# A change to a kernel

A Trainium2 kernel in raw Bass. Each change is traced through the code before it is run; then its result is given, and at the end why.

## The inputs

The reference program's inputs, by name, type and shape:

~~~text
L0_attn_x: float32 [16, 512, 128]
L0_attn_Wq: float32 [128, 128]
L0_attn_bq: float32 [128]
L0_attn_Wk: float32 [128, 128]
L0_attn_bk: float32 [128]
L0_attn_Wv: float32 [128, 128]
L0_attn_bv: float32 [128]
L0_attn_Wo: float32 [128, 128]
L0_attn_bo: float32 [128]
L0_ffn_gate_w: float32 [8, 128]
L0_ffn_w1: float32 [8, 512, 128]
L0_ffn_w2: float32 [8, 128, 512]
L0_ffn_w3: float32 [8, 512, 128]
~~~

## The kernel

This version passes the check below. Parts that the changes do not touch are left out, as marked.

~~~python
from contextlib import ExitStack
import numpy as np
import concourse.bass as bass
from concourse import mybir
P = 128
NB, L, D = 16, 512, 128
NH = 16
DK = D // NH
NT = NB * L
QC = L // P
HG = 4
NG = NH // HG
# ... lines 13 to 18 left out
E, F = 8, 512
# ... lines 20 to 31 left out
EPS = 1e-5
# ... lines 33 to 35 left out
def layer(nc, xT, x, wqT, wkT, wvT, woT, bq, bk, bv, bo, gateT, w1T, w3T, w2T, out):
    f32, bf16, i32 = mybir.dt.float32, mybir.dt.bfloat16, mybir.dt.int32
    ALU, ACT, AXX = mybir.AluOpType, mybir.ActivationFunctionType, mybir.AxisListType.X
# ... lines 39 to 46 left out
    with ctx:
        def sb(name, shape, dt=f32):
            return ctx.enter_context(nc.sbuf_tensor(name + "_sb", shape, dt))
        def sem(name):
            return ctx.enter_context(nc.semaphore(name))
# ... lines 52 to 74 left out
        qk_parts = [sb(f"{n}_parts", [P, PARTS, L], bf16) for n in "qk"]
        VE = [sb(f"values{n}", [P, QC, NH, VW]) for n in range(2)]
        notkey0 = sb("notkey0", [P, 1])
        warm = sb("warm", [P, 1])
        rowmax = [sb(f"rowmax{n}", [P, HG * QC]) for n in range(2)]
        negmax = [sb(f"negmax{n}", [HG * QC, P]) for n in range(2)]
        negmax_parts = [sb(f"negmax_parts{n}", [HG * QC, MR, P], bf16) for n in range(2)]
        TN = sb("TN", [P, NG, L // VW, VW])
        recips = sb("recips", [P, 3, NG * QC * HG])
        T1, T2 = (sb(n, [P, NG, L // VW, DK]) for n in ("T1", "T2"))
        attn = sb("attn", [P, L // VW, NG, DK])
        attnT = sb("attnT", [D, L])
# ... lines 87 to 93 stand in the diff
        eoff = sb("eoff", [P, E])
        top = sb("top", [P, 2, QC])
        mags = sb("magnitudes", [P, QC, E])
        rank = sb("rank", [P, QC])
        H = sb("H", [P, 2, QC, E])
        Hs = sb("Hs", [P, QC, E])
        place = sb("place", [P, QC, E])
        dist = sb("dist", [P, 2, QC, E])
        absl = sb("absl", [P, QC, E])
        factor = sb("factor", [P, 2, QC, E])
        kept = sb("kept", [P, 2, QC, E])
# ... lines 105 to 110 stand in the diff
        XE = [sb(f"sent{n}", [P, QC, 2, ROW]) for n in range(2)]
        padrow = sb("padrow", [P, ROW])
        partition = sb("partition", [P, 1])
        tile_no = sb("tile_no", [1, TILES])
        table_words = maxima_sb[1][0:1, :, :].rearrange("p n q -> p (n q)").bitcast(f32)
        table_at = [0]
        def table(words):
            first = table_at[0]
            table_at[0] += words
            return table_words[:, first:table_at[0]]
        expert, row0, woff, tile_step = (table(TILES) for n in range(4))
        cnt, tiles, cum, taken, move, upto, start = (table(E) for n in range(7))
# ... lines 123 to 177 left out
        s_cleared = sem("values_and_rows_cleared")
        s_parts_stored, STORES = [sem(f"{n}_parts_stored") for n in "qk"], (16, 16 * 3)
        s_qk_loaded, UNIT_LOADS = [sem(f"qk_loaded{n}") for n in range(2 * NG)], 16 * 2
        s_maxima_in, MAXIMA_LOADS = [sem(f"maxima_operands_loaded{n}") for n in range(MB)], 16 * 2 * 2
        s_v_step = sem("values_without_key0")
        s_mx_ready, s_mx_done = sem("mx_ready"), sem("mx_done")
        s_m_split, s_m_split_step = sem("m_split"), sem("m_split_step")
        s_m_loaded = [sem(f"m_loaded{n}") for n in range(2)]
        s_ring_ready, s_ring_done = sem("ring_ready"), sem("ring_done")
        s_pv_ready, s_acc_drained = sem("pv_ready"), sem("acc_drained")
        s_norm, s_at = sem("norm_step"), sem("attn_transposed")
# ... lines 189 to 194 stand in the diff
        s_w13, s_w2 = sem("expert_weights_in"), sem("expert_weights_out")
        s_xg = [sem(f"xg_loaded{n}") for n in range(RING)]
        s_xb_in = [sem(f"row_blocks_loaded{n}") for n in range(BRING)]
        s_turned = sem("rows_turned")
        s_up, s_lin, s_silu, s_h = sem("up_ready"), sem("lin_ready"), sem("silu_done"), sem("h_done")
        s_w_copied = sem("tile_weights_copied")
        s_y_ready, s_y = sem("y_ready"), sem("y_drained")
        s_y_out = [sem(f"y_scattered{n}") for n in range(YRING)]
        s_f_in = [sem(f"final_loaded{n}") for n in range(FRING)]
        s_f_step, s_f_rstd, s_f_sum = sem("final_step"), sem("final_rstd"), sem("final_sum")
        s_f_norm = sem("final_norm")
        s_f_stored = [sem(f"final_stored{n}") for n in range(RRING)]
        s_f_vareps = sem("final_vareps")
        UNITS, STEPS = NB * NG, 2 * QC
        PERIODS = range(-2, NB * NG)
        def is_unit(u):
            return 0 <= u < UNITS
        def is_seq(b):
            return 0 <= b < NB
        BEHIND = {(0, 3): ("k1", 2), (1, 3): ("v0", 1), (1, 5): ("v1", 1), (1, 7): ("px", -2),
                  (2, 5): ("wo0", -1), (2, 7): ("wo1", -1), (3, 3): ("q0", 3), (3, 5): ("q1", 3), (3, 7): ("k0", 3)}
# ... lines 216 to 223 stand in the diff
            ring_count += 1
        for p in PERIODS:
            for k in range(STEPS):
                if is_unit(p):
                    ring_at["st", p, 2 * k] = ring_count
                    ring_at["st", p, 2 * k + 1] = ring_count + 1
                    ring_count += 2
                if k == 1 and is_unit(p + 1):
                    ring_at["mT", p + 1] = ring_count
                    ring_count += 1
                if (p, k) in ONCE:
                    ring_at[ONCE[p, k]] = ring_count
                    ring_count += 1
                if p > -2 and (p % NG, k) in BEHIND:
                    name, off = BEHIND[p % NG, k]
                    if is_seq(p // NG + off):
# ... lines 240 to 261 left out
        def score_queries(b, g):
            return q_parts_d[b % 2, :, :, HG * g * L:HG * (g + 1) * L].rearrange("t d q -> (t d) q")\
                .unsqueeze(1).to_broadcast([PARTS * DK, PARTS, HG * L])
# ... lines 265 to 280 left out
            return (s_first_split, 8 - which) if b == 0 else (s_split, split_no(b, which) + 1)
        def halves(t):
            return HALVES if t < FULL else 1
        def rows_in(t):
            return s_xg[t % RING], 16 * (t // RING + 1)
        def blocks_in(t):
            return s_xb_in[t % BRING], 16 * (P // VW) * (t // BRING + 1)
        def blocks(t):
            return XB[t % BRING][:, 0:P * halves(t)]
        def rows_out(t):
            return s_y_out[t % YRING], 16 * sum(halves(n) for n in range(t % YRING, t + 1, YRING))
# ... lines 292 to 298 stand in the diff
            def load_xT(b):
                if is_seq(b - 2):
                    sp.wait_ge(s_ring_ready, ring_at["v1", b - 2] + 1)
                sp.dma_start(xT_sb[b % 2][:, :], xT[:, b * L:(b + 1) * L]).then_inc(s_xT[b % 2], 16)
            load_xT(0)
            sp.dma_start(wk_sb[:, :], wkT).then_inc(s_weights_qk, 16)
            load_xT(1)
            for dst, src in ((wvg_sb[:, 0:D], wvT), (gate_sb[:, :], gateT)):
                sp.dma_start(dst, src).then_inc(s_weights, 16)
            for j in range(HG):
                sp.dma_start(wo_sb[VW * j:VW * (j + 1), :],
                             woT.rearrange("(g j d) n -> j g d n", j=HG, d=DK)[j]).then_inc(s_weights, 16)
            sp.dma_start(bv_sb[:, :], bv.to_broadcast([P, D])).then_inc(s_weights, 16)
            sp.dma_start(bo_sb[:, :], bo.to_broadcast([P, D])).then_inc(s_weights, 16)
            def by_head(planes):
                return planes.rearrange("t d (h q) -> (d h) t q", q=L)
            def load_x(b):
                if is_seq(b - 1):
                    sp.wait_ge(s_ysum, b)
                sp.dma_start(x_sb[:, :, :], x_b[b]).then_inc(s_x, 16)
            def store_parts(b, which):
                sp.wait_ge(*split_done(b, which))
                if is_seq(b - 2):
# ... lines 322 to 387 left out
            for p in PERIODS[1:]:
# ... lines 389 to 391 left out
                if g == 1 and is_seq(b - 1):
                    load_x(b - 1)
                if g == 1 and is_seq(b + 2):
# ... lines 395 to 403 left out
                if UNITS - 2 * NG < p <= UNITS - NG:
                    load_weights(p - 1, s_w13, (W1, w1T), (W3, w3T))
                elif p > UNITS - NG:
# ... lines 407 to 414 left out
            sp.wait_ge(s_pv_ready, UNITS - NG)
            sp.wait_ge(s_mx_ready, QC * UNITS)
# ... lines 417 to 433 left out
            for t in range(TILES + 2):
                if t == 2:
                    load_weights(UNITS - 1, s_w2, (W2, w2T))
# ... lines 437 to 449 left out
            sp.wait_ge(s_pv_ready, UNITS)
# ... lines 451 to 468 left out
        def _(pe):
# ... lines 470 to 511 left out
            def behind(name, b):
# ... lines 513 to 531 left out
                                                start=True, stop=True)
                elif name in ("v0", "v1"):
                    for i in range(QC // 2):
                        c = QC // 2 * int(name[1:]) + i
                        last = nc.tensor.matmul(bank[:, (D + E) * i:(D + E) * (i + 1)], xT_sb[b % 2][:, P * c:P * (c + 1)],
                                                wvg_sb[:, :], start=True, stop=True)
                elif name in ("wo0", "wo1"):
                    pe.wait_ge(s_at, b + 1)
                    if b == 0:
                        pe.wait_ge(s_ring_done, ring_at["gw", 0] + 1)
                    for i in range(QC // 2):
                        c = QC // 2 * int(name[2:]) + i
# ... lines 544 to 550 stand in the diff
                last.then_inc(s_ring_ready, 1)
            pe.wait_ge(s_pool_const, 1)
            spare = ones[:, :].bitcast(bf16)
            for n in range(WARMING[0]):
                nc.tensor.matmul(acc_ps[:, 0, 0:2 * P], spare[:, 0:P], spare[:, :], start=True, stop=True)
            for what in BEFORE:
                behind(*what)
            for n in range(WARMING[1]):
                nc.tensor.matmul(acc_ps[:, 0, 0:2 * P], spare[:, 0:P], spare[:, :], start=True, stop=True)
            for p in PERIODS:
                b, g = divmod(p, NG)
                for k in range(STEPS):
# ... lines 563 to 582 left out
                    if p > -2 and (g, k) in BEHIND:
                        name, off = BEHIND[g, k]
                        if is_seq(b + off):
# ... lines 586 to 625 left out
            def beside(t, place):
                if t == 0:
                    for c in (0, 1) if place == 0 else (2, 3):
                        values(UNITS - 1, c)
                if (t, place) in TAIL_RING:
                    behind(*TAIL_RING[t, place])
            pe.wait_ge(s_mx_done, QC * UNITS)
# ... lines 633 to 653 left out
        def _(act):
# ... lines 655 to 673 left out
            def behind(name, b):
# ... lines 675 to 678 left out
                if name in ("q0", "q1", "k0", "k1"):
# ... lines 680 to 682 left out
                    done = nc.scalar.activation(full[which][:, half(name)], bank[:, 0:L // 2], ACT.Identity,
                                                bias=(bq_sb, bk_sb)[which][:, 0:1])
                elif name == "gc":
                    nc.scalar.activation(wvg_sb[:, D:D + E], bank[:, 0:E], ACT.Copy)
                    done = nc.scalar.activation(ysum[:, 0:2, :], bank[:, P:3 * P].rearrange("p (n d) -> p n d", n=2), ACT.Copy)
                elif name == "gw":
                    nc.scalar.activation(wog_sb[:, D:D + E], bank[:, 0:E], ACT.Copy)
                    done = nc.scalar.activation(bog_sb[:, :], bank[:, E:2 * E], ACT.Copy)
                elif name in ("v0", "v1"):
                    chunks = slice(QC // 2 * int(name[1:]), QC // 2 * (int(name[1:]) + 1))
# ... lines 693 to 699 left out
                    nc.scalar.activation(xgate[b % 3][:, chunks, :], rows[:, :, D:D + E], ACT.Copy)
                    done = nc.scalar.activation(VE[b % 2][:, chunks, :, DK:2 * DK],
                                                rows[:, :, 0:D].rearrange("p c (h d) -> p c h d", h=NH), ACT.Copy)
                elif name in ("wo0", "wo1"):
                    chunks = slice(QC // 2 * int(name[2:]), QC // 2 * (int(name[2:]) + 1))
# ... lines 705 to 707 left out
                    done = nc.scalar.activation(attn_out[:, chunks, :], bank[:, 0:QC // 2 * (D + E)]
                                                .rearrange("p (c d) -> p c d", c=QC // 2), ACT.Copy)
                elif name == "px":
                    done = nc.scalar.activation(prefix[:, :, :, :], bank[:, 0:2 * QC * E]
                                                .rearrange("p (s c e) -> p s c e", s=2, c=QC), ACT.Copy)
                done.then_inc(s_ring_done, 1)
            def magnitudes(b):
                act.wait_ge(s_logits, b + 1)
                if b > 0:
                    act.wait_ge(s_rt, RT * b)
                nc.scalar.activation(mags[:, :, :], LL[:, 0, :, :], ACT.Abs).then_inc(s_mags, 1)
            def routing_exp(b):
                act.wait_ge(s_rt, RT * b + 8)
# ... lines 721 to 727 stand in the diff
                if t >= 2:
                    act.wait_ge(s_lin, 2 * (t - 1))
                if t == FIRST:
                    act.wait_ge(s_tab_done, 3)
                expert = act.value_load(woff_i[0:1, t:t + 1], min_val=0, max_val=(E - 1) * F)
                for to, held in ((W1T, W1), (W3T, W3)):
                    nc.scalar.activation(to[t % 2], held[:, bass.ds(expert, F)], ACT.Copy, scale=2.0)\
                      .then_inc(s_w_copied, 1)
            for what in BEFORE:
                behind(*what)
            act.wait_ge(*first_stored(0))
            for r in range(2):
                nc.scalar.dma_start(maxima_rows(QM, 0, r), maxima_queries(0)).then_inc(maxima_in(0)[0], 16)
            for p in PERIODS:
                b, g = divmod(p, NG)
                for k in range(STEPS):
# ... lines 744 to 750 left out
                    if p > -2 and (g, k) in BEHIND:
                        name, off = BEHIND[g, k]
                        if is_seq(b + off):
                            behind(name, b + off)
                    if g == 0 and k % 2 == 1 and is_seq(b - 2):
                        normed_rows(b - 2, k // 2)
                    if (g, k) == (0, 2) and is_seq(b - 2):
                        magnitudes(b - 2)
                    if (g, k) == (0, 6) and is_seq(b - 2):
                        routing_exp(b - 2)
                    if (p, k) == (UNITS - 1, 5):
# ... lines 762 to 765 left out
            for t in range(TILES):
# ... lines 767 to 772 left out
                if t == 0:
                    act.wait_ge(s_pv_ready, UNITS - 1)
# ... lines 775 to 783 left out
                for place in range(2):
                    if (t, place) in TAIL_RING:
                        behind(*TAIL_RING[t, place])
# ... lines 787 to 796 left out
        def _(dve):
# ... lines 798 to 800 left out
            def lead(which):
# ... lines 802 to 805 left out
                V.tensor_tensor(exact[:, :], exact[:, :], parts[:, 0, :], ALU.subtract).then_inc(s_first_split, 1)
                dve.wait_ge(s_first_split, n + 2)
                V.tensor_copy(parts[:, 1, :], exact[:, :]).then_inc(s_first_split, 1)
            def rest(which):
                exact, parts = full[which], qk_parts[which]
                dve.wait_ge(s_first_split, 6 + (which == 0))
                V.tensor_tensor(parts[:, 2, :], exact[:, :], parts[:, 1, :], ALU.subtract).then_inc(s_first_split, 1)
# ... lines 813 to 817 left out
            def maxima(u, c):
# ... lines 819 to 822 left out
                V.tensor_reduce(rowmax[u % 2][:, :].rearrange("p (j c) -> p j c", c=QC)[:, :, c], mx_ps[:, :, :], axis=AXX,
                                op=ALU.max, negate=True).then_inc(s_mx_done, 1)
            def sums_by_query(u):
                b, g = divmod(u, NG)
                if g == 0 and b > 0:
                    dve.wait_ge(s_norm, NORM * (b - 1) + 7)
# ... lines 829 to 831 left out
            def second_sums(b):
                dve.wait_ge(s_acc_drained, NG * (b + 1))
                dve.wait_ge(s_norm, NORM * b)
                V.scalar_tensor_tensor(out=recips[:, 1, :], in0=SUMS[:, :, 2 * DK], scalar=1e-9, in1=SUMS[:, :, 2 * DK + 1],
                                       op0=ALU.mult, op1=ALU.max).then_inc(s_norm, 1)
            def reciprocals(b):
                dve.wait_ge(s_norm, NORM * b + 2)
                V.reciprocal(recips[:, 0, :], recips[:, 0, :]).then_inc(s_norm, 1)
            def attn_to_rows(b):
                dve.wait_ge(s_norm, NORM * (b + 1))
                if b > 0:
                    dve.wait_ge(s_ring_ready, ring_at["wo1", b - 1] + 1)
# ... lines 844 to 857 stand in the diff
                return x.unsqueeze(2).to_broadcast([P, QC, E])
            def per_choice(x):
                return x.unsqueeze(1).to_broadcast([P, 2, QC, E])
            def route(rb, step):
                par = rb % 2
                def rt(n):
                    dve.wait_ge(s_rt, RT * rb + n)
                if step in (0, 6):
                    if step == 0:
                        dve.wait_ge(s_logits, rb + 1)
                    rt(step)
                    s = step // 6
                    done = V.tensor_reduce(top[:, s, :], LL[:, s, :, :], axis=AXX, op=ALU.max)
                elif step in (1, 7):
                    rt(step)
                    s = step // 6
                    done = V.scalar_tensor_tensor(out=dist[:, s, :, :], in0=LL[:, s, :, :], scalar=-1.0,
                                                  in1=per_chunk(top[:, s, :]), op0=ALU.mult, op1=ALU.add)
                elif step in (2, 8):
                    rt(step)
                    done = V.scalar_tensor_tensor(out=absl[:, :, :], in0=dist[:, step // 6, :, :], scalar=0.0,
                                                  in1=rev[:, :, :], op0=ALU.is_equal, op1=ALU.mult)
                elif step in (3, 9):
                    rt(step)
                    done = V.tensor_reduce(rank[:, :], absl[:, :, :], axis=AXX, op=ALU.max)
                elif step in (4, 10):
                    rt(step)
                    done = V.tensor_tensor(H1 if step == 4 else H2, absl[:, :, :], per_chunk(rank[:, :]), ALU.is_equal)
                elif step == 5:
# ... lines 887 to 923 stand in the diff
                step_of_tab[0] += 1
                ins.then_inc(s_tab, 1)
                dve.wait_ge(s_tab, step_of_tab[0])
            def whole_tiles(n, rows):
                tb(V.tensor_copy(tabi[:, :], n))
                tb(V.tensor_scalar(tabi[:, :], tabi[:, :], rows.bit_length() - 1, None, ALU.logical_shift_right))
                tb(V.tensor_copy(tiles, tabi[:, :]))
            def running_sum():
                of, into = padded[:, 0, :], padded[:, 1, :]
                tb(V.tensor_copy(of[:, E:2 * E], tiles))
                for shift in (1, 2):
                    tb(V.tensor_tensor(into[:, E:2 * E], of[:, E:2 * E], of[:, E - shift:2 * E - shift], ALU.add))
                    of, into = into, of
                tb(V.tensor_tensor(cum, of[:, E:2 * E], of[:, E - 4:2 * E - 4], ALU.add))
            def tile_places(first, last):
                ge, gn = tile_by_expert(first, last)
                which = slice(first, last)
                def by_tile(x):
                    return x.unsqueeze(1).to_broadcast([1, last - first, E])
                tb(V.tensor_scalar(move, tiles, -1.0, None, ALU.mult))
                tb(V.tensor_tensor(move, move, start, ALU.subtract))
                tb(V.tensor_tensor(move[:, 0:E - 1], move[:, 0:E - 1], start[:, 1:E], ALU.add))
                tb(V.tensor_tensor(ge, tile_no[:, 0:last - first].unsqueeze(2).to_broadcast([1, last - first, E]),
                                   by_tile(cum), ALU.is_ge))
                tb(V.tensor_reduce(expert[:, which], ge, axis=AXX, op=ALU.add))
            def tile_steps(first, last):
                ge, gn = tile_by_expert(first, last)
                no = tile_step[:, 0:last - first]
                tb(V.tensor_tensor(gn, ge, move.unsqueeze(1).to_broadcast([1, last - first, E]), ALU.mult))
                tb(V.tensor_reduce(no, gn, axis=AXX, op=ALU.add))
            def tile_rows(first, last, rows):
                which = slice(first, last)
                no = tile_step[:, 0:last - first]
                tb(V.tensor_tensor(no, tile_no[:, 0:last - first], no, ALU.add))
                tb(V.tensor_tensor(no, no, start[:, 0:1].to_broadcast([1, last - first]), ALU.add))
                tb(V.tensor_scalar(row0[:, which], expert[:, which], float(REGION), None, ALU.mult))
                tb(V.scalar_tensor_tensor(out=row0[:, which], in0=no, scalar=float(rows), in1=row0[:, which],
                                          op0=ALU.mult, op1=ALU.add))
                tb(V.tensor_copy(row0_i[:, which], row0[:, which]))
                tb(V.tensor_scalar(woff[:, which], expert[:, which], float(E - 1), float(F), ALU.min, ALU.mult))
                V.tensor_copy(woff_i[:, which], woff[:, which]).then_inc(s_tab_done, 1)
            def take(n):
                tb(V.tensor_scalar(upto, cum, float(n), None, ALU.min))
                tb(V.tensor_tensor(upto[:, 1:E], upto[:, 1:E], cum[:, 0:E - 1], ALU.subtract))
                tb(V.tensor_scalar(upto, upto, 0.0, None, ALU.max))
                tb(V.tensor_tensor(taken, taken, upto, ALU.add))
            def first_tables():
                dve.wait_ge(*stored(NB - 1, 0))
                dve.wait_ge(s_offs, OFFS * ROUTED + 1)
# ... lines 973 to 975 left out
                tb(V.tensor_tensor(cnt, offs[0:1, 0, :], eoff[0:1, :], ALU.subtract))
                whole_tiles(cnt, TK)
                running_sum()
                tile_places(0, FIRST)
            def full_by_expert():
                tb(V.tensor_tensor(cnt, offs[0:1, QC, :], eoff[0:1, :], ALU.subtract))
                whole_tiles(cnt, TK)
                tb(V.tensor_tensor(tiles, tiles, taken, ALU.subtract))
                tb(V.tensor_copy(start, taken))
                running_sum()
            def rest_by_expert():
                tb(V.tensor_scalar_add(cnt, cnt, float(P - 1)))
                whole_tiles(cnt, P)
# ... lines 989 to 995 stand in the diff
                    if k == 0 and is_unit(p - 2):
                        sums_by_query(p - 2)
                    if k % 2 == 0 and is_unit(p + 2):
                        maxima(p + 2, k // 2)
                    if is_seq(b - 1):
                        if (g, k) == (1, 0):
                            second_sums(b - 1)
                        elif (g, k) == (1, 2):
                            reciprocals(b - 1)
                        elif (g, k) == (2, 2):
# ... lines 1006 to 1014 stand in the diff
                    if is_seq(b - 2) and (g, k) in ROUTE and (p, k) not in LAST_ROUTES:
                        for step in ROUTE[g, k]:
                            route(b - 2, step)
                    if (g, k) == (3, 0) and is_seq(b - 1):
                        ln_stats(b - 1, range(0, 2))
                    if (p, k) == (UNITS - 2, 2):
                        first_tables()
                    if (p, k) == (UNITS - 1, 6):
                        for at in LAST_ROUTES:
                            for step in ROUTE[at[0] % NG, at[1]]:
                                route(NB - 3, step)
                        take(FIRST)
            def tail(t):
                if t == 0:
                    for step in range(0, 9):
                        route(NB - 2, step)
                    sums_by_query(UNITS - 2)
# ... lines 1032 to 1055 stand in the diff
                elif t == 22:
                    full_by_expert()
                elif t == 24:
                    tile_places(FIRST, FULL)
                    tile_steps(FIRST, FULL)
                elif t == 26:
                    tile_rows(FIRST, FULL, TK)
                elif t == 28:
                    take(FULL - FIRST)
                elif t == 30:
                    rest_by_expert()
                elif t == 32:
# ... lines 1068 to 1079 left out
            for t in range(TILES + 1):
# ... lines 1081 to 1086 left out
                if is_tile(t - 1):
# ... lines 1088 to 1091 left out
                    for w in range(halves(t - 1)):
                        at = TK * ((t - 1) % 2) + D * w
                        row = XG[(t - 1) % RING][:, w, :]
                        last = V.scalar_tensor_tensor(out=YO[(t - 1) % YRING][:, w, :], in0=y_ps[:, at:at + D],
                                                      scalar=row[:, D + 1:D + 2], in1=row[:, 0:D],
                                                      op0=ALU.mult, op1=ALU.add)
                    last.then_inc(s_y, 1)
                if is_tile(t):
                    dve.wait_ge(s_silu, t + 1)
                    n = P * halves(t)
                    for s in range(2):
                        part = slice(FC // 2 * s, FC // 2 * (s + 1))
                        dve.wait_ge(s_lin, 2 * t + s + 1)
                        V.tensor_tensor(HH[t % 2][:, part, 0:n], lin_ps[:, part, 0:n], SG[t % 2][:, part, 0:n], ALU.mult)\
                         .then_inc(s_h, 1)
            for b in range(NB):
# ... lines 1108 to 1115 left out
                for c in range(QC):
                    dve.wait_ge(s_f_step, 2 * QC * b + c + 1)
                    V.bn_aggr(f_meanvar[:, n, c, :], f_stats[:, n, c, :]).then_inc(s_f_step, 1)
                dve.wait_ge(s_f_step, 2 * QC * (b + 1))
                V.tensor_scalar(f_vareps[:, n, :], f_meanvar[:, n, :, 1], EPS, None, ALU.add)\
                 .then_inc(s_f_vareps, 1)
        @block.gpsimd
        def _(pool):
# ... lines 1124 to 1134 left out
            cst(G.tensor_scalar(centre[:, :], ident[:, :], -1.0 / D, 2.0, ALU.add, ALU.mult))
# ... lines 1136 to 1140 left out
            cst(G.tensor_scalar(eoff[:, :], eoff[:, :], 64.0, None, ALU.mult))
# ... lines 1142 to 1151 left out
            def split_negmax(u):
# ... lines 1153 to 1157 left out
                G.tensor_tensor(negmax_parts[u % 2][:, 1, :], negmax[u % 2][:, :], negmax_parts[u % 2][:, 0, :],
                                ALU.subtract).then_inc(s_m_split, 1)
            def split_lead(b, which):
# ... lines 1161 to 1168 left out
                G.tensor_tensor(exact[:, :], exact[:, :], parts[:, 0, :], ALU.subtract).then_inc(s_split_step, 1)
            def split_rest(b, which):
# ... lines 1171 to 1175 left out
                G.tensor_tensor(parts[:, 2, :], exact[:, :], parts[:, 1, :], ALU.subtract).then_inc(s_split, 1)
            def values_with_bias(b):
# ... lines 1178 to 1181 left out
                G.tensor_tensor(VEb[:, :, :, 0:DK], VEb[:, :, :, DK:2 * DK],
                                bv_sb[:, :].rearrange("p (h d) -> p h d", h=NH).unsqueeze(1)
                                           .to_broadcast([P, QC, NH, DK]), ALU.add).then_inc(s_v_step, 1)
            def values_without_key0(b):
                VEb = VE[b % 2]
                pool.wait_ge(s_v_step, 3 * b + 1)
                G.tensor_scalar(VEb[:, 0, :, DK:2 * DK], VEb[:, 0, :, 0:DK], notkey0[:, 0:1], None,
                                ALU.mult).then_inc(s_v_step, 1)
# ... lines 1190 to 1195 left out
            def per_head(n):
                return recips[:, n, :].unsqueeze(2).to_broadcast([P, NG * L // VW, DK])
            def product_of_sums(b):
                pool.wait_ge(s_norm, NORM * b + 1)
                G.tensor_tensor(product, second, z, ALU.mult).then_inc(s_norm, 1)
            def normalise_second(b):
                pool.wait_ge(s_norm, NORM * b + 3)
                G.tensor_tensor(inverse2, product, z, ALU.mult).then_inc(s_norm, 1)
                pool.wait_ge(s_norm, NORM * b + 4)
                G.tensor_tensor(product, product, second, ALU.mult).then_inc(s_norm, 1)
                G.tensor_tensor(by_head(T2), SUMS[:, :, DK:2 * DK], per_head(2), ALU.mult).then_inc(s_norm, 1)
            def normalise_first(b):
                pool.wait_ge(s_norm, NORM * b + 6)
                G.tensor_tensor(by_head(T1), SUMS[:, :, 0:DK], per_head(0), ALU.mult).then_inc(s_norm, 1)
            def normalised_sum(b):
                pool.wait_ge(s_norm, NORM * b + 7)
                if b > 0:
                    pool.wait_ge(s_at, b)
                G.tensor_tensor(attn[:, :, :, :].rearrange("p c g d -> p g c d"), T1[:, :, :, :], T2[:, :, :, :],
                                ALU.add).then_inc(s_norm, 1)
            def add_bo(b):
# ... lines 1217 to 1219 left out
                G.tensor_tensor(x_sb[:, :, :], x_sb[:, :, :],
                                bo_sb[:, :].unsqueeze(1).to_broadcast([P, QC, D]), ALU.add).then_inc(s_xb, 1)
            def residual(b):
                pool.wait_ge(s_ring_done, ring_at["wo1", b] + 1)
                if b > 0:
                    pool.wait_ge(s_logits, b)
                G.tensor_tensor(pregate[:, :, :], attn_out[:, :, D:D + E], xgate[b % 3][:, :, :], ALU.add)\
                 .then_inc(s_pre, 1)
                pool.wait_ge(s_xb, b + 1)
                if b > 0:
                    pool.wait_ge(s_sent_step, SENT_STEPS * b)
                G.tensor_tensor(ysum[:, :, :], attn_out[:, :, 0:D], x_sb[:, :, :], ALU.add).then_inc(s_ysum, 1)
            def inverse_deviation(b):
                pool.wait_ge(s_ln, LN * (b + 1))
                if b > 0:
# ... lines 1235 to 1256 stand in the diff
                G.tensor_copy(second, first).then_inc(s_sent_step, 1)
                G.tensor_copy(XE[b % 2][:, :, :, D].bitcast(i32).rearrange("p c s -> p s c"), dest[:, :, :])\
                 .then_inc(s_sent_step, 1)
                pool.wait_ge(s_sent_step, SENT_STEPS * b + QC + 2)
# ... lines 1261 to 1268 stand in the diff
                    pool.wait_ge(s_offs, OFFS * b)
                G.tensor_copy(offs[:, 0, :], offs[:, QC, :] if b > 0 else eoff[:, :]).then_inc(s_offs, 1)
# ... lines 1271 to 1276 stand in the diff
                for c in chunks:
                    G.indirect_dma_start(rows_d, bass.IndirectOffsetOnAxis(ap=pos[b % 2][:, s, c:c + 1], axis=0),
                                         XE[b % 2][:, c, s, :], None).then_inc(s_scattered, 16)
            def store_spare_rows():
                r = E * REGION
                G.dma_start(rows_d[r:r + E * TK, :].rearrange("(e p) w -> p e w", p=P),
                            padrow[:, :].unsqueeze(1).to_broadcast([P, E * HALVES, ROW])).then_inc(s_scattered, 16)
            def clear(n):
                cst(G.memset(VE[n][:, :, :, :], 0.0))
                cst(G.memset(VE[n][:, :, :, 2 * DK:2 * DK + 2], 1.0))
                cst(G.tensor_scalar(VE[n][:, 0, :, 2 * DK + 1], VE[n][:, 0, :, 2 * DK + 1], notkey0[:, 0:1],
                                    None, ALU.mult))
                G.memset(XE[n][:, :, :, :], 0.0).then_inc(s_cleared, 1)
            def beside_reduction(p, w):
                if is_unit(p + 2):
                    pool.wait_ge(s_mx_ready, QC * (p + 2) + w + 1)
            def chunk(n):
                return n // QC, range(n % QC, n % QC + 1)
            def scatter_chunk(b, n):
                if is_seq(b):
# ... lines 1297 to 1304 left out
            beside_reduction(-1, 1)
# ... lines 1306 to 1308 left out
            for p in PERIODS[2:]:
# ... lines 1310 to 1312 left out
                if g == 0:
                    beside_reduction(p, 0)
                    if is_seq(b + 2):
                        split_lead(b + 2, 0)
                    beside_reduction(p, 1)
# ... lines 1318 to 1320 left out
                    beside_reduction(p, 2)
                    if is_seq(b + 2):
                        split_rest(b + 2, 0)
                    beside_reduction(p, 3)
                    if is_seq(b + 2):
                        split_lead(b + 2, 1)
                    scatter_chunk(b - 3, 1)
                elif g == 1:
                    beside_reduction(p, 0)
                    if is_seq(b - 2):
                        finish_sent(b - 2)
                    scatter_chunk(b - 3, 2)
                    beside_reduction(p, 1)
                    if is_unit(p + 1):
                        split_negmax(p + 1)
                    if is_seq(b - 1):
                        product_of_sums(b - 1)
                    scatter_chunk(b - 3, 3)
                    beside_reduction(p, 2)
# ... lines 1340 to 1345 stand in the diff
                elif g == 2:
                    beside_reduction(p, 0)
                    if is_seq(b - 1):
                        normalised_sum(b - 1)
                    scatter_chunk(b - 3, 5)
                    beside_reduction(p, 1)
                    if is_unit(p + 1):
                        split_negmax(p + 1)
                    if is_seq(b - 2):
                        count_rows(b - 2)
                    beside_reduction(p, 2)
                    if is_seq(b + 2):
                        split_rest(b + 2, 1)
                    scatter_chunk(b - 3, 6)
                    beside_reduction(p, 3)
                    if is_seq(b - 1):
                        add_bo(b - 1)
                    scatter_chunk(b - 3, 7)
                else:
                    beside_reduction(p, 0)
                    if is_seq(b - 1):
                        residual(b - 1)
                    beside_reduction(p, 1)
                    if is_unit(p + 1):
                        split_negmax(p + 1)
                    if is_seq(b + 1):
                        values_with_bias(b + 1)
# ... lines 1373 to 1379 stand in the diff
                        for s in range(2):
# ... lines 1381 to 1386 stand in the diff
                    product_of_sums(b)
                    normalise_second(b)
                    normalise_first(b)
                    normalised_sum(b)
                elif t == 2:
                    count_rows(b - 1)
                elif t == 4:
                    finish_sent(b - 1)
                elif t == 5:
                    residual(b)
                elif t == 7:
# ... lines 1398 to 1406 left out
            for t in range(TILES):
                tail(t)
                pool.wait_ge(s_y, t + 1)
                for w in range(halves(t)):
                    G.indirect_dma_start(y_d, bass.IndirectOffsetOnAxis(
                        ap=XG[t % RING][:, w, D:D + 1].bitcast(i32), axis=0), YO[t % YRING][:, w, :], None,
                        bounds_check=2 * NT - 1, oob_is_err=False).then_inc(s_y_out[t % YRING], 16)
            for b in range(NB):
# ... lines 1415 to 1418 left out
                G.tensor_scalar(f_negmean[:, n, :], f_meanvar[:, n, :, 0], -1.0, None, ALU.mult).then_inc(s_f_rstd, 1)
# ... lines 1420 to 1422 left out
                G.tensor_tensor(f_shift[:, n, :], f_negmean[:, n, :], f_rstd[:, n, :], ALU.mult).then_inc(s_f_rstd, 1)
# ... lines 1424 to 1453 left out
~~~

## The check

Each version is built for the chip and then run in the instruction-level simulator with its race detector on. The run must end, and the outputs must be finite and agree with the reference within bounds. A version can fail by a data race, a semaphore race, a deadlock, NaN or inf, wrong values, a read of memory that it has not written, or a refusal by the build. The simulator fills memory that was never written with NaN and refuses most reads of bytes that still belong to an earlier tile. The race detector takes semaphore waits and drains, with what follows from them, as order. Queue order serves between TensorE's matmuls and transposes, except in the row-tile case below; on another engine it does not order a compute instruction's write after an earlier compute instruction's read, whatever the distance. It also counts as data races, when nothing orders them, two engines on one PSUM bank and 32-partition quadrant, reads included; two matmuls from different row tiles of one tiling mode into one bank and quadrant; and two Pool instructions in which different Q7 cores both read or both write the same 16 partitions, the cores being counted from each operand's start partition. A wait on an engine's compute instruction covers its earlier compute instructions. Most reads of SBUF or PSUM bytes last written under another tensor's name are refused, padding included.

## Change 1, to the kernel above

~~~diff
--- before.py
+++ after.py
@@ -87,7 +87,7 @@
         attn_out = sb("attn_out", [P, QC, D + E])
         ysum = sb("ysum", [P, QC, D])
         stats = sb("stats", [P, QC, 6])
-        meanvar = sb("meanvar", [P, QC, 2])
+        twice_mean, twice_var, apart, apart2 = (sb(n, [P, QC]) for n in ("twice_mean", "twice_var", "apart", "apart2"))
         minushalf, rstd, shift = (sb(n, [P, QC]) for n in ("minushalf", "rstd", "shift"))
         LL = sb("logits", [P, 2, QC, E])
         rev = sb("rev", [P, QC, E])
@@ -105,6 +105,7 @@
         expd = sb("expd", [P, 2, QC, E])
         wsum = sb("wsum", [P, 2, QC])
         prefix = sb("prefix", [P, 2, QC, E])
+        placed = sb("placed", [P, 2, QC, E])
         offs = sb("offs", [P, QC + 1, E])
         pos = [sb(f"pos{n}", [P, 2, QC], i32) for n in range(2)]
         dest = sb("dest", [P, 2, QC])
@@ -189,6 +190,8 @@
         s_xb, s_ysum = sem("x_plus_bo"), sem("residual_sum")
         s_ln, s_rstd = sem("ln_step"), sem("rstd_done")
         s_rt, s_expd, s_offs = sem("route_step"), sem("expd_done"), sem("offsets_step")
+        s_chosen = sem("chosen_halves_added")
+        s_place, s_places = sem("place_added"), sem("places_by_choice")
         s_sent_step, s_scattered = sem("sent_x"), sem("scattered")
         s_tab, s_tab_done = sem("table_step"), sem("table_done")
         s_ends, s_pad = sem("expert_ends"), sem("padding_stored")
@@ -216,8 +219,8 @@
         BEFORE = (("q0", 0), ("q1", 0), ("k0", 0), ("k1", 0))
         ONCE = {(-2, 1): ("gc", 0), (-2, 2): ("gw", 0), (-2, 3): ("v0", 0), (-2, 4): ("v1", 0), (-2, 5): ("q0", 1),
                 (-2, 6): ("q1", 1), (-2, 7): ("k0", 1), (-1, 0): ("k1", 1)}
-        ROUTE = {(0, 0): range(0, 3), (0, 2): range(3, 6), (0, 4): range(6, 9), (1, 0): range(9, 10), (1, 4): range(10, 13),
-                 (2, 0): range(13, 16), (2, 4): range(16, 19), (3, 0): range(19, 20)}
+        ROUTE = {(0, 0): range(0, 3), (0, 2): range(3, 6), (0, 4): range(6, 9), (1, 0): range(9, 10), (1, 4): range(10, 12),
+                 (2, 0): range(12, 14), (2, 4): range(14, 16), (3, 4): range(16, 17)}
         ring_at, ring_count = {}, 0
         for what in BEFORE:
             ring_at[what] = ring_count
@@ -292,7 +295,7 @@
         def is_tile(t):
             return 0 <= t < TILES
         SPARE, SENT = 16, 16 * 2 * QC
-        NORM, LN, RT, SENT_STEPS, OFFS = 8, 2 * QC, 20, QC + 3, QC + 1
+        NORM, LN, RSTD, RT, SENT_STEPS, OFFS = 8, QC, 9, 17, QC + 3, QC + 1
         block = ctx.enter_context(nc.Block())
         @block.sync
         def _(sp):
@@ -544,7 +547,7 @@
                         last = nc.tensor.matmul(bank[:, (D + E) * i:(D + E) * (i + 1)], attnT[:, P * c:P * (c + 1)],
                                                 wog_sb[:, :], start=True, stop=True)
                 elif name == "px":
-                    pe.wait_ge(s_rt, RT * b + 12)
+                    pe.wait_ge(s_chosen, b + 1)
                     nc.tensor.matmul(bank[:, 0:QC * E], upper[:, :], Hs[:, :, :], start=True, stop=True)
                     last = nc.tensor.matmul(bank[:, QC * E:2 * QC * E], ones[:, :], Hs[:, :, :],
                                             start=True, stop=True)
@@ -721,7 +724,7 @@
                 nc.scalar.activation(expd[:, :, :, :], dist[:, :, :, :], ACT.Exp, scale=-1.0).then_inc(s_expd, 1)
             def normed_rows(b, c):
                 if c == 0:
-                    act.wait_ge(s_rstd, 4 * (b + 1))
+                    act.wait_ge(s_rstd, RSTD * (b + 1))
                 nc.scalar.activation(XE[b % 2][:, c, 0, 0:D], ysum[:, c, :], ACT.Identity, scale=rstd[:, c:c + 1],
                                      bias=shift[:, c:c + 1]).then_inc(s_sent_step, 1)
             def copy_weights(t):
@@ -844,14 +847,10 @@
                 V.transpose(attnT[:, :], attn[:, :, :, :].rearrange("p c g d -> p (c g d)")).then_inc(s_at, 1)
             def ln_stats(b, chunks):
                 dve.wait_ge(s_ysum, b + 1)
+                if b > 0:
+                    dve.wait_ge(s_rstd, RSTD * (b - 1) + 3)
                 for c in chunks:
                     V.bn_stats(stats[:, c, :], ysum[:, c, :]).then_inc(s_ln, 1)
-            def ln_moments(b, chunks):
-                if b > 0:
-                    dve.wait_ge(s_rstd, 4 * b)
-                for c in chunks:
-                    dve.wait_ge(s_ln, LN * b + c + QC)
-                    V.bn_aggr(meanvar[:, c, :], stats[:, c, :]).then_inc(s_ln, 1)
             H1, H2 = H[:, 0, :, :], H[:, 1, :, :]
             L1, L2 = LL[:, 0, :, :], LL[:, 1, :, :]
             def per_chunk(x):
@@ -887,37 +886,28 @@
                     rt(step)
                     done = V.scalar_tensor_tensor(out=L2, in0=H1, scalar=-BIG, in1=L1, op0=ALU.mult, op1=ALU.add)
                 elif step == 11:
-                    rt(step)
-                    done = V.tensor_tensor(Hs[:, :, :], H1, H2, ALU.add)
-                elif step == 12:
                     dve.wait_ge(s_mags, rb + 1)
                     done = V.tensor_tensor(factor[:, :, :, :], per_choice(mags[:, :, :]),
                                            top[:, :, :].unsqueeze(3).to_broadcast([P, 2, QC, E]), ALU.max)
-                elif step == 13:
+                elif step == 12:
                     rt(step)
                     done = V.scalar_tensor_tensor(out=kept[:, :, :, :], in0=factor[:, :, :, :], scalar=JITTER2,
                                                   in1=dist[:, :, :, :], op0=ALU.mult, op1=ALU.is_ge)
-                elif step == 14:
+                elif step == 13:
                     rt(step)
                     dve.wait_ge(s_expd, rb + 1)
                     done = V.tensor_tensor(factor[:, :, :, :], kept[:, :, :, :], expd[:, :, :, :], ALU.mult)
-                elif step == 15:
+                elif step == 14:
                     rt(step)
                     done = V.tensor_reduce(wsum[:, :, :], factor[:, :, :, :], axis=AXX, op=ALU.add)
-                elif step == 16:
+                elif step == 15:
                     rt(step)
                     if is_seq(rb - 2):
                         dve.wait_ge(s_scattered, SPARE + SENT * (rb - 1))
                     done = V.reciprocal(XE[par][:, :, :, D + 1].rearrange("p c s -> p s c"), wsum[:, :, :])
-                elif step == 17:
-                    dve.wait_ge(s_offs, OFFS * (rb + 1))
-                    done = V.tensor_tensor(place[:, :, :], prefix[:, 0, :, :], offs[:, 0:QC, :], ALU.add)
-                elif step == 18:
-                    rt(step)
-                    done = V.tensor_tensor(factor[:, :, :, :], H[:, :, :, :], per_choice(place[:, :, :]), ALU.mult)
-                elif step == 19:
-                    rt(step)
-                    done = V.tensor_reduce(pos[par][:, :, :], factor[:, :, :, :], axis=AXX, op=ALU.max)
+                elif step == 16:
+                    dve.wait_ge(s_places, rb + 1)
+                    done = V.tensor_reduce(pos[par][:, :, :], placed[:, :, :, :], axis=AXX, op=ALU.max)
                 done.then_inc(s_rt, 1)
             step_of_tab = [0]
             def tb(ins):
@@ -989,7 +979,7 @@
                 tb(V.tensor_scalar(start, taken, float(HALVES), None, ALU.mult))
                 tb(V.tensor_tensor(tiles, tiles, start, ALU.subtract))
                 running_sum()
-            LAST_ROUTES = ((UNITS - 2, 4), (UNITS - 1, 0))
+            LAST_ROUTES = ((UNITS - 2, 4), (UNITS - 1, 4))
             for p in PERIODS:
                 b, g = divmod(p, NG)
                 for k in range(STEPS):
@@ -1006,9 +996,6 @@
                             attn_to_rows(b - 1)
                         elif (g, k) == (3, 2):
                             ln_stats(b - 1, range(2, 4))
-                            ln_moments(b - 1, range(0, 1))
-                        elif (g, k) == (3, 4):
-                            ln_moments(b - 1, range(1, 4))
                     if (p, k) == (UNITS - 1, 0):
                         tile_steps(0, FIRST)
                         tile_rows(0, FIRST, TK)
@@ -1032,24 +1019,22 @@
                 elif t == 1:
                     sums_by_query(UNITS - 1)
                     second_sums(NB - 1)
-                    for step in range(9, 14):
+                    for step in range(9, 13):
                         route(NB - 2, step)
                 elif t == 2:
                     reciprocals(NB - 1)
-                    for step in range(14, 17):
+                    for step in range(13, 16):
                         route(NB - 2, step)
                 elif t == 4:
-                    for step in range(17, 20):
-                        route(NB - 2, step)
+                    route(NB - 2, 16)
                     attn_to_rows(NB - 1)
                 elif t == 7:
                     ln_stats(NB - 1, range(QC))
-                    ln_moments(NB - 1, range(QC))
                 elif t in (12, 13):
-                    for step in range(0, 8) if t == 12 else range(8, 14):
+                    for step in range(0, 8) if t == 12 else range(8, 13):
                         route(NB - 1, step)
                 elif t in (15, 19):
-                    for step in range(14, 17) if t == 15 else range(17, 20):
+                    for step in range(13, 16) if t == 15 else range(16, 17):
                         route(NB - 1, step)
                 elif t == 20:
                     V.tensor_copy(end_i[:, :], offs[0:1, QC, :]).then_inc(s_ends, 1)
@@ -1235,22 +1220,30 @@
                     pool.wait_ge(s_sent_step, SENT_STEPS * (b - 1) + QC)
                 if b >= 2:
                     pool.wait_ge(s_scattered, SPARE + SENT * (b - 1))
-                G.tensor_scalar(rstd[:, :], meanvar[:, :, 1], EPS, 4.0, ALU.add, ALU.mult).then_inc(s_rstd, 1)
-                pool.wait_ge(s_rstd, 4 * b + 1)
+                n = RSTD * b
+                G.tensor_tensor(twice_mean[:, :], stats[:, :, 1], stats[:, :, 4], ALU.add).then_inc(s_rstd, 1)
+                G.tensor_tensor(twice_var[:, :], stats[:, :, 2], stats[:, :, 5], ALU.add).then_inc(s_rstd, 1)
+                G.tensor_tensor(apart[:, :], stats[:, :, 1], stats[:, :, 4], ALU.subtract).then_inc(s_rstd, 1)
+                pool.wait_ge(s_rstd, n + 3)
+                G.tensor_scalar(twice_var[:, :], twice_var[:, :], 4.0 / D, 4.0 * EPS, ALU.mult, ALU.add).then_inc(s_rstd, 1)
+                G.tensor_tensor(apart2[:, :], apart[:, :], apart[:, :], ALU.mult).then_inc(s_rstd, 1)
+                pool.wait_ge(s_rstd, n + 5)
+                G.tensor_tensor(rstd[:, :], twice_var[:, :], apart2[:, :], ALU.add).then_inc(s_rstd, 1)
+                pool.wait_ge(s_rstd, n + 6)
                 pool.wait_ge(s_pre, 2 * b + 1)
                 G.tensor_tensor(pregate[:, :, :], pregate[:, :, :],
                                 bog_sb[:, :].unsqueeze(1).to_broadcast([P, QC, E]), ALU.add).then_inc(s_pre, 1)
                 G.tensor_tensor(rstd[:, :], rstd[:, :], minushalf[:, :], ALU.pow).then_inc(s_rstd, 1)
-                pool.wait_ge(s_rstd, 4 * b + 2)
+                pool.wait_ge(s_rstd, n + 7)
                 pool.wait_ge(s_pre, 2 * b + 2)
                 if b > 0:
                     pool.wait_ge(s_rt, RT * b)
                     pool.wait_ge(s_mags, b)
                 G.tensor_tensor(LL[:, 0, :, :], pregate[:, :, :],
                                 rstd[:, :].unsqueeze(2).to_broadcast([P, QC, E]), ALU.mult).then_inc(s_logits, 1)
-                G.tensor_tensor(shift[:, :], meanvar[:, :, 0], rstd[:, :], ALU.mult).then_inc(s_rstd, 1)
-                pool.wait_ge(s_rstd, 4 * b + 3)
-                G.tensor_scalar(shift[:, :], shift[:, :], -1.0, None, ALU.mult).then_inc(s_rstd, 1)
+                G.tensor_tensor(shift[:, :], twice_mean[:, :], rstd[:, :], ALU.mult).then_inc(s_rstd, 1)
+                pool.wait_ge(s_rstd, n + 8)
+                G.tensor_scalar(shift[:, :], shift[:, :], -0.5, None, ALU.mult).then_inc(s_rstd, 1)
             def finish_sent(b):
                 first, second = XE[b % 2][:, :, 0, 0:D], XE[b % 2][:, :, 1, 0:D]
                 pool.wait_ge(s_sent_step, SENT_STEPS * b + QC)
@@ -1261,8 +1254,6 @@
                 G.tensor_scalar(dest[:, :, :], dest[:, :, :], float(L), None, ALU.add).then_inc(s_sent_step, 1)
             def count_rows(b):
                 pool.wait_ge(s_ring_done, ring_at["px", b] + 1)
-                if b > 0:
-                    pool.wait_ge(s_rt, RT * (b - 1) + 18)
                 if b == ROUTED + 1:
                     pool.wait_ge(s_tab_done, 1)
                 if b > 0:
@@ -1271,6 +1262,15 @@
                 for c in range(QC):
                     pool.wait_ge(s_offs, OFFS * b + 1 + c)
                     G.tensor_tensor(offs[:, c + 1, :], offs[:, c, :], prefix[:, 1, c, :], ALU.add).then_inc(s_offs, 1)
+                pool.wait_ge(s_offs, OFFS * (b + 1))
+                G.tensor_tensor(place[:, :, :], prefix[:, 0, :, :], offs[:, 0:QC, :], ALU.add).then_inc(s_place, 1)
+                pool.wait_ge(s_place, b + 1)
+                pool.wait_ge(s_rt, RT * b + 11)
+                G.tensor_tensor(placed[:, :, :, :], H[:, :, :, :], place[:, :, :].unsqueeze(1).to_broadcast([P, 2, QC, E]),
+                                ALU.mult).then_inc(s_places, 1)
+            def chosen(b):
+                pool.wait_ge(s_rt, RT * b + 11)
+                G.tensor_tensor(Hs[:, :, :], H[:, 0, :, :], H[:, 1, :, :], ALU.add).then_inc(s_chosen, 1)
             def scatter(b, s, chunks=range(QC)):
                 pool.wait_ge(s_rt, RT * (b + 1))
                 pool.wait_ge(s_sent_step, SENT_STEPS * (b + 1))
@@ -1340,6 +1340,8 @@
                     if is_seq(b - 1):
                         normalise_second(b - 1)
                     beside_reduction(p, 3)
+                    if is_seq(b - 2):
+                        chosen(b - 2)
                     if is_seq(b - 1):
                         normalise_first(b - 1)
                     scatter_chunk(b - 3, 4)
@@ -1373,7 +1375,6 @@
                     beside_reduction(p, 2)
                     if is_seq(b + 1):
                         values_without_key0(b + 1)
-                    beside_reduction(p, 3)
                     if is_seq(b - 1):
                         inverse_deviation(b - 1)
                     if b == NB - 1:
@@ -1381,6 +1382,8 @@
                             scatter(b - 2, s)
             def tail(t):
                 b = NB - 1
+                if t in (0, 12):
+                    chosen(NB - 2 if t == 0 else b)
                 if t == 0:
                     add_bo(b)
                 elif t == 1:
~~~

### Trace

1. The hunks in order.
- `meanvar` becomes `twice_mean`, `twice_var`, `apart`, `apart2`, each [128,4] fp32. `placed` [128,2,4,8] is added (256 bytes per partition).
- Semaphores `s_chosen`, `s_place`, `s_places` are added.
- `ROUTE` is renumbered to steps 0..16. `LN` goes 8 to 4, `RSTD` is 9, `RT` goes 20 to 17.
- PE `px` waits on `s_chosen`. ACT `normed_rows` waits on `RSTD * (b + 1)`.
- `ln_moments` is removed, and `ln_stats` gains a wait.
- `route` loses the Hs, place and placed steps, and 16 waits on `s_places`. `LAST_ROUTES` and the DVE tail follow.
- Pool `inverse_deviation` is rewritten. `count_rows` loses one wait and gains two products. `chosen` is new, called in g==1 and in tails 0 and 12. One `beside_reduction(p, 3)` goes.

2. Does the statistics arithmetic hold? With D=128 the even and odd halves hold 64 each. If fields 1 and 4 are means and 2 and 5 are sums of squared deviations, variance is (M2e+M2o)/128 + ((me-mo)/2)^2. Four times that plus 4·EPS is `4.0 / D` times the sum, plus `4.0 * EPS`, plus `apart2`. The old code formed (var+EPS)·4, the same quantity. Shift was -mean·rstd; now it is `-0.5` times twice_mean·rstd. The Trainium skill does not say what the statistics fields hold, so that reading is an assumption; only rounding would change under it.

3. `s_rstd` per sequence: three sums (3), scaling (4), square (5), sum (6), `pow` (7), shift product (8), `-0.5` (9). The waits n+3, n+5, n+6, n+7, n+8 match their producers, and ACT waits on 9(b+1). For b=15, n=135 and ACT waits for 144.

4. Is `stats` overwritten while Pool reads it? `ln_stats(b)` waits `RSTD * (b - 1) + 3`: for b=1, 3; for b=15, 129. All three readers of the previous sequence have then completed. In the other direction Pool waits `s_ln >= LN * (b + 1)`, 4 for b=0 and 64 for b=15, and each sequence makes exactly four `bn_stats`.

5. Pool reuse, where queue order does not protect a write after a read. `twice_mean` is last read by increment 8, and Pool waits n+8. `apart` and `twice_var` are read by increments 5 and 6, both waited on. `apart2` is read by increment 6. `rstd` is read by the LL product, which precedes increment 8, so that wait covers it; ACT's reads are covered by `s_sent_step` at `SENT_STEPS * (b - 1) + QC`. `shift` is covered by the same wait.

6. Route numbering. Step 4 writes H1, 5 writes L2, 6 to 9 work on the second choice and 10 writes H2, so `s_rt` is 17b+11 once H is complete. `chosen` and `placed` both wait for that. Then come 11 factor, 12 kept, 13 product, 14 wsum, 15 reciprocal, 16 pos: 17 increments. ROUTE covers 0-2, 3-5, 6-8, 9, 10-11, 12-13, 14-15, 16. Tails: 0-8, 9-12, 13-15, 16 for sequence 14; 0-7, 8-12, 13-15, 16 for 15. None is missed or repeated. `LAST_ROUTES` points at (2,4) and (3,4), both keys present, giving 14-16 for sequence 13.

7. Step 11 has no `rt(step)`. Does it race? It reads `top`, written by 0 and 6, and step 7 waited for 6. It writes `factor`, whose last reader is now step 14 of the previous sequence; step 15 waited `rt(15)`. Step 13 overwrites `factor` after `rt(13)`. `mags` comes through `s_mags`. Step 16 omits `rt(16)` too, but touches only `placed` and `pos`; the old scatter's hold on `pos` was taken at step 15 through `s_scattered`.

8. Is `H` overwritten before Pool reads it? Step 4 of b+1 follows step 16 of b, which waits `s_places >= b+1`. That increment is on the `placed` product, and Pool's earlier `chosen(b)` is covered by it. Closed.

9. `Hs` is written by `chosen(b)` while PE may read the old one. Pool's `count_rows(b-1)` waited on `ring_at["px", b - 1] + 1`, raised by ACT after PE's px matmuls. Pool reaches `chosen(b)` after that, the tails included.

10. `count_rows` lost `s_rt, RT * (b - 1) + 18`, which guarded `offs` against DVE. The reader is now Pool's own `place(b-1)` add. Is it complete before `offs[:, 0, :]` is rewritten? Pool waits for px(b), px(b) waited for `s_chosen >= b+1`, and `chosen(b)` lies after that add on Pool; the wait covers the earlier instruction. The same chain orders the `place` overwrite after the old `placed` product. The new `placed` write follows `s_rt >= 17b+11`, beyond step 16 of b-1 (17b).

11. ACT rewrites `prefix` in px(b+1). Its readers, the `offs` adds and the `place` add of b, precede `chosen(b+1)` on Pool, which gates PE and through it ACT. DVE's later `offs[0:1, QC, :]` reads at t 20 and 22 follow step 16's `s_places` wait, which follows all `offs` adds. The early table read keeps `s_offs, OFFS * ROUTED + 1` and the `s_tab_done` guard.

12. Can the main loop stall? In g=1, `chosen(b-2)` needs DVE k=4 and PE's px comes at k=7. The preceding `beside_reduction(p, 3)` needs mx chunk 3 of p+2, whose PE line is left out. `normalise_second` needs `reciprocals` at k=2. Step 16 at (3,4) needs `count_rows` from g=2. In g=3 Pool's `inverse_deviation(b-1)` now awaits DVE k=4 through `s_rt >= 17(b-1)`, while `ln_stats` needs `residual`, which is ahead of it. In the last period the missing steps run at (UNITS-1,6), and nothing printed there waits for that call.

13. Does the removed `beside_reduction(p, 3)` carry data order? It waits on `s_mx_ready` only. The next period begins with `beside_reduction(p, 0)` for a higher count, and `inverse_deviation` has its own waits on `s_ln`, `s_pre`, `s_rt` and `s_mags`. No printed access relied on it.

14. Tail. Pool tail 0 waits for sequence 14's step 10, issued in DVE tail 1, whose `second_sums` waits only on `s_acc_drained` and `s_norm`, raised earlier. Pool tail 12 waits for step 10 in DVE tail 13; Pool has scattered tiles 0..11, enough for the YO ring to reach 12. `count_rows(14)` at Pool tail 2 needs y(1), drained at DVE t=2, before DVE tail 4 wants `s_places`. `TAIL_RING` and the late Pool tail are left out; px there already depended on DVE tails 1 and 13, so only Pool's hop is new.

15. Legality. The new Pool instructions use SBUF fp32 operands starting at partition 0, so core splits agree. Every new buffer is written by Pool before its first read. The growth is about 300 bytes, and three semaphores join a count that cannot be formed here.

16. No fault found. The riskiest new access is the rewrite of `offs` and `place` without the DVE wait, closed by `pe.wait_ge(s_chosen, b + 1)` followed by Pool's `s_ring_done` wait. Residual risk lies in the omitted tail placement and the statistics format. The forecast is a pass.

Verdict before the run: it passes the check (chance of passing: 84 in 100).

### Result

The version passed the check. It also gave the right result on a Trainium2 chip.

## Why change 1 passed

A near version deadlocked:

~~~text
DeadlockException: Deadlock detected!
simulate(): machine quiescent with 6 timeline(s) still parked — deadlock:
  Core 0: DVE waits for PL, PL waits for DVE.
  Core 0: DVE is stuck at I-20105 (EventSemaphore, just before kernel.py:852): residual_sum (Sem147) is 14 and must be >= 15. PL I-23982 (TensorTensor, kernel.py:1215) would add 1, but comes 11 instructions after I-23964, where PL is stuck; 1 more instruction would add to it.
  Core 0: PL is stuck at I-23964 (TensorTensor, kernel.py:1268): route_step (Sem150) is 235 and must be >= 236. DVE I-20113 (TensorReduce, kernel.py:901) would add 1, but comes 6 instructions after I-20105, where DVE is stuck; 36 more instructions would add to it.
[cut]
~~~

From that version to this one:

~~~diff
--- before.py
+++ after.py
@@ -106,4 +106,5 @@
         wsum = sb("wsum", [P, 2, QC])
         prefix = sb("prefix", [P, 2, QC, E])
+        placed = sb("placed", [P, 2, QC, E])
         offs = sb("offs", [P, QC + 1, E])
         pos = [sb(f"pos{n}", [P, 2, QC], i32) for n in range(2)]
@@ -907,5 +908,5 @@
                 elif step == 16:
                     dve.wait_ge(s_places, rb + 1)
-                    done = V.tensor_reduce(pos[par][:, :, :], factor[:, :, :, :], axis=AXX, op=ALU.max)
+                    done = V.tensor_reduce(pos[par][:, :, :], placed[:, :, :, :], axis=AXX, op=ALU.max)
                 done.then_inc(s_rt, 1)
             step_of_tab = [0]
@@ -1265,6 +1266,6 @@
                 G.tensor_tensor(place[:, :, :], prefix[:, 0, :, :], offs[:, 0:QC, :], ALU.add).then_inc(s_place, 1)
                 pool.wait_ge(s_place, b + 1)
-                pool.wait_ge(s_rt, RT * b + 15)
-                G.tensor_tensor(factor[:, :, :, :], H[:, :, :, :], place[:, :, :].unsqueeze(1).to_broadcast([P, 2, QC, E]),
+                pool.wait_ge(s_rt, RT * b + 11)
+                G.tensor_tensor(placed[:, :, :, :], H[:, :, :, :], place[:, :, :].unsqueeze(1).to_broadcast([P, 2, QC, E]),
                                 ALU.mult).then_inc(s_places, 1)
             def chosen(b):
~~~

The fragile place is the last use of `count_rows` in the main loop, for sequence 13. `LAST_ROUTES` holds steps 14, 15 and 16 of that sequence back to `(UNITS - 1, 6)`, while Pool reaches `count_rows(13)` in period `UNITS - 2`. The line that keeps it safe is `pool.wait_ge(s_rt, RT * b + 11)`: 17·13 + 11 = 232, met once step 10 has written H2. Step 10 runs at `(1, 4)`, which is not deferred.

The near version wrote the product into `factor`, whose last reader is step 14, so it had to wait for `RT * b + 15` = 236. The message shows `route_step` at 235, exactly steps 0 to 13 done. The missing increment belongs to DVE I-20113, a TensorReduce, which is step 14. DVE was parked earlier, at I-20105, on `residual_sum` 14 against 15: `ln_stats(14)` waits for `residual(14)`, which Pool issues after I-23964. Each engine waited for something behind the other's wait.

A buffer of its own, `placed`, removes the tie to step 14. It is rewritten for b only after `s_rt` reaches 17b + 11, beyond step 16 of b-1, which read it. The rule comes from the code, and the message shows the cycle: a wait may name only a step that its producer issues without needing this engine's later work.

The trace in hindsight. The forecast was right. Step 6 found that H is complete at 17b+11 and which steps `LAST_ROUTES` defers; step 10 closed the reuse of `placed`. Step 12 is false in "nothing printed there waits for that call". In period `UNITS - 1` Pool waits for 17·14 = 238 in `inverse_deviation(14)` and again in `scatter(13, s)`, and only the deferred call raises `s_rt` to that. Neither wait hangs, because `residual(14)`, which DVE needs first, is earlier on Pool. Step 12 also did not test `count_rows(13)` against the deferred steps, the place where the near version stopped. Step 1 is wrong in a detail that changes nothing: `count_rows` gains one sum, `place`, and one product, `placed`, not two products. The result settles the doubts about the statistics fields (step 2, an assumption) and about tail placement (step 14, which rests partly on left-out lines).

To carry over. When work moves to another engine and a wait names a step count, evaluate that count for the last sequences, where a table such as `LAST_ROUTES` delays steps, and see whether the delayed producer sits behind a wait on this engine's later work. Reusing a scratch buffer can raise the count past that point.
